# A change to a kernel

A Trainium2 kernel in raw Bass. Each change is traced through the code before it is run; then its result is given, and at the end why.

## The inputs

From the reference program:

~~~python
kernel_name = 'mk_macaron_d1_jaxref_r4_c71fda'
_drawn_inputs = setup_inputs
def setup_inputs(seed: int=0):
    np.random.seed(seed)
    _w = jnp.asarray
    def _L0_attn_setup():
        import jax, jax.numpy as jnp
        import numpy as np
        D_MODEL = 256
        key = jax.random.key(seed)
        kx, kq, kk, kv, ko = jax.random.split(key, 5)
        s = 1.0 / np.sqrt(D_MODEL)
        return {'x': jax.random.normal(kx, (4, 1024, D_MODEL), dtype=jnp.float32), 'W_q': jax.random.normal(kq, (D_MODEL, D_MODEL), dtype=jnp.float32) * s, 'W_k': jax.random.normal(kk, (D_MODEL, D_MODEL), dtype=jnp.float32) * s, 'W_v': jax.random.normal(kv, (D_MODEL, D_MODEL), dtype=jnp.float32) * s, 'W_o': jax.random.normal(ko, (D_MODEL, D_MODEL), dtype=jnp.float32) * s}
    _L0_attn_in = _L0_attn_setup()
    def _L0_ffn_setup():
        import jax, jax.numpy as jnp
        import numpy as np
        B, S, H, FF, E = (4, 1024, 256, 1024, 8)
        EPS = 1e-05
        key = jax.random.key(seed)
        ks = jax.random.split(key, 8)
        std = 0.02
        return {'x': jax.random.normal(ks[0], (B, S, H), jnp.float32), 'norm_weight': jnp.ones((H,), jnp.float32), 'router_w': jax.random.normal(ks[1], (E, H), jnp.float32) * std, 'router_b': jnp.zeros((E,), jnp.float32), 'fc1_w': jax.random.normal(ks[2], (E, FF, H), jnp.float32) * std, 'fc1_b': jnp.zeros((E, FF), jnp.float32), 'fc2_w': jax.random.normal(ks[3], (E, H, FF), jnp.float32) * std, 'fc2_b': jnp.zeros((E, H), jnp.float32)}
    _L0_ffn_in = _L0_ffn_setup()
    _d = {'L0_attn_x': _L0_attn_in['x'], 'L0_attn_W_q': _L0_attn_in['W_q'], 'L0_attn_W_k': _L0_attn_in['W_k'], 'L0_attn_W_v': _L0_attn_in['W_v'], 'L0_attn_W_o': _L0_attn_in['W_o'], 'L0_ffn_norm_weight': _L0_ffn_in['norm_weight'], 'L0_ffn_router_w': _L0_ffn_in['router_w'], 'L0_ffn_router_b': _L0_ffn_in['router_b'], 'L0_ffn_fc1_w': _L0_ffn_in['fc1_w'], 'L0_ffn_fc1_b': _L0_ffn_in['fc1_b'], 'L0_ffn_fc2_w': _L0_ffn_in['fc2_w'], 'L0_ffn_fc2_b': _L0_ffn_in['fc2_b']}
    _x0 = _d['L0_attn_x']
    _d['L0_attn_x'] = jax.random.normal(jax.random.fold_in(jax.random.key(seed), 1), (32, 512, 256), dtype=_x0.dtype)
    del _x0
    return _d
def setup_inputs(seed=0):
    import zlib
    import numpy as np
    out = dict(_drawn_inputs(seed))
    spreads = {'L0_ffn_norm_weight': (1.0, 0.2),
     'L0_ffn_router_b': (0.0, 0.525),
     'L0_ffn_fc1_b': (0.0, 0.276),
     'L0_ffn_fc2_b': (0.0, 0.1)}
    factors = {}
    for name, (base, spread) in spreads.items():
        noise = np.random.default_rng([zlib.crc32(name.encode()), seed]).standard_normal(out[name].shape)
        drawn = base * np.exp(spread * noise) if base else spread * noise
        out[name] = jnp.asarray(drawn.astype(out[name].dtype))
    for name, factor in factors.items():
        out[name] = (out[name] * factor).astype(out[name].dtype)
    return out
~~~

## The kernel

This version passes the check below. Parts that the changes do not touch are left out, as marked.

~~~python
from contextlib import ExitStack
import concourse.bass as bass
from concourse import mybir
from concourse.alu_op_type import AluOpType as ALU
F32 = mybir.dt.float32
F16 = mybir.dt.float16
BF16 = mybir.dt.bfloat16
I32 = mybir.dt.int32
U32 = mybir.dt.uint32
U16 = mybir.dt.uint16
I16 = mybir.dt.int16
ACT = mybir.ActivationFunctionType
# ... lines 13 to 15 left out
        self.engine, self.sem, self.n = engine, sem, 0
# ... lines 17 to 21 left out
    def link(self, instruction):
        self.done(instruction)
        self.sync()
# ... lines 25 to 27 left out
def macaron(nc, x, wq, wk, wv, wo, wo_t, norm_w, router_t, router_b, fc1_t, fc1_b, fc2_t, fc2_b, out):
    P = 128
    B, S, D = x.shape
    T = B * S
    NE, _, FF = fc1_t.shape
    CAP = T // NE
    NT = T // P
    KD = D // P
    KF = FF // P
    TG = S // P
    NG = T // S
    NC = CAP // S
    SLOTS = CAP // P
    FC1 = (2, 3, 7)
    EPS = 1e-5
    WS = 64.0
    HS = 16.0
    YS = WS * HS
    SCORE = 1.0 / (D ** 0.5 * WS)
    XS = 16.0
    BITS = 30
    ROUNDS = ((BITS - 16) // 2, 8)
    SEARCH = sum(ROUNDS)
    OPENS = (0, ROUNDS[0])
    UNITS = [4.0 ** (n - 1 - i) for n in ROUNDS for i in range(n)]
    KEYS = T * NE // P
    FOLD = 64
# ... lines 55 to 58 left out
    RING = 4
    WIDE = 8
    YS_RING = 4
# ... lines 62 to 67 stand in the diff
    x1_d = nc.dram_tensor("x1_d", [T, D], F32).ap()
    z_d = nc.dram_tensor("z_d", [T, D], F32).ap()
    gate_d = nc.dram_tensor("gate_d", [NE * T, 1], F32).ap()
# ... lines 71 to 73 left out
    with ctx:
        def sb(name, shape, dt, stack=ctx):
            return stack.enter_context(nc.sbuf_tensor(name, shape, dt))
# ... lines 77 to 82 left out
        before = sb("before", [P, P], F32)
        before_h = sb("before_h", [P, P], F16)
        ones_h = sb("ones_h", [P, P], F16)
        apart = sb("apart", [P, P], I32)
        same_one = sb("same_one", [P, P], F16)
        same_neg = sb("same_neg", [P, P], F16)
        ahead_of = sb("ahead_of", [P, SEARCH, 3], F32)
        unit = sb("unit", [P, SEARCH, 3], F32)
        same_two = sb("same_two", [P, P], F16)
        iota_i = sb("iota_i", [P, P], I32)
        slot_row = sb("slot_row", [P, SLOTS * P], F16)
        slot_id = sb("slot_id", [P, SLOTS], F32)
# ... lines 95 to 102 stand in the diff
        eps_eps = sb("eps_eps", [P, 2, TG], F32)
        minus_one = sb("minus_one", [P, 2, TG], F32)
# ... lines 105 to 113 left out
        g_h = sb("g_h", [P, KD, D], F16)
        g_l = sb("g_l", [P, KD, D], F16)
        m_h = sb("m_h", [P, KD, D], F16)
        m_l = sb("m_l", [P, KD, D], F16)
# ... lines 118 to 134 left out
        zsx = sb("zsx", [P, 2, TG], F32)
        zbx = sb("zbx", [P, 2, TG], F32)
# ... lines 137 to 149 left out
        gate = sb("gate", [P, NE, P], F32, ffn)
# ... lines 151 to 167 left out
        xe = sb("xe", [P, 2, TG, D], F32, ffn)
        xs = sb("xs", [P, TG, 2, D], F16, ffn)
# ... lines 170 to 178 left out
        ys = sb("ys", [P, 2, TG, D], F32, shared)
        yb = sb("yb", [P, 2, TG, D], F32, shared)
        shared.close()
        rout = ExitStack()
        thr = sb("thr", [P, 1], I32, rout)
        cand = sb("cand", [P, 3], F32, rout)
# ... lines 185 to 191 stand in the diff
        passed = sb("passed", [P, 1], F32, rout)
        below_it = sb("below_it", [P, 1], F32, rout)
        found_f = sb("found_f", [P, 1], F32, rout)
        above_it = sb("above_it", [P, 1], F32, rout)
        over_it = sb("over_it", [P, 1], F32, rout)
        beyond = sb("beyond", [P, 1], F16, rout)
# ... lines 198 to 228 left out
        def bank(i):
            return ps[i // 2][:, i % 2, :]
# ... lines 231 to 234 left out
        s_gm, s_gmh = sem("s_gm"), sem("s_gmh")
# ... lines 236 to 248 left out
        s_gate, s_gate_d = sem("s_gate"), sem("s_gate_d")
        s_weight = [sem(f"s_weight{c}") for c in range(NC)]
        s_over, s_beyond = sem("s_over"), sem("s_beyond")
        s_cut, s_signs = sem("s_cut"), sem("s_signs")
        s_exp, s_pt, s_prr, s_cnt, s_sum, s_tot = (sem(n) for n in ("s_exp", "s_pt", "s_prr", "s_cnt", "s_sum", "s_tot"))
# ... lines 254 to 258 left out
        s_xsh, s_xsl = sem("s_xsh"), sem("s_xsl")
        s_h, s_gelu, s_hh, s_hl = sem("s_h"), sem("s_gelu"), sem("s_hh"), sem("s_hl")
        s_y, s_yb, s_ys = sem("s_y"), sem("s_yb"), sem("s_ys")
# ... lines 262 to 270 left out
        s_lows = sem("s_lows")
# ... lines 272 to 279 left out
            return len(SOFT[0]) * layer + b + 1
# ... lines 281 to 294 stand in the diff
            return 0 <= g < NG
# ... lines 296 to 310 left out
        def _(sp):
# ... lines 312 to 316 left out
            def attention_weights():
                for dst, src in ((wst[:, 0], wq.rearrange("(k p) e -> p k e", p=P)),
                                 (wst[:, 1], wk.rearrange("(k p) e -> p k e", p=P)),
                                 (wst[:, 2], wv.rearrange("(k p) e -> p k e", p=P)),
                                 (wst[:, 3], wo_t.rearrange("(k p) e -> p k e", p=P)),
                                 (wst[:, 4], wo.rearrange("(k p) e -> p k e", p=P))):
                    sp.dma_start(dst, src).then_inc(s_wst, 16)
# ... lines 324 to 332 left out
            def ffn_loads(layer):
                N0, E0 = layer * NC * NE, layer * NE
                LAST = NC * NE
                def w1_in(E):
                    wait(sp, s_w1, KD * E)
                    sp.dma_start(w1_st[:, :, :], fc1_t[E - E0].rearrange("(k p) f -> p k f", p=P)).then_inc(s_w1d, 16)
                def w2_in(E):
                    wait(sp, s_w2, 4 * E)
                    wait(sp, s_b2, E)
                    sp.dma_start(w2_st[:, :, :], fc2_t[E - E0].rearrange("(k p) d -> p k d", p=P)).then_inc(s_w2d, 16)
                    sp.dma_start(b2_st[:, :], fc2_b[E - E0].rearrange("(a d) -> a d", a=1).broadcast_to([P, D])).then_inc(s_b2d, 16)
                def columns(n):
                    wait(sp, s_h, KF * (n - 1))
                    for t in range(TG):
                        sp.wait_ge(s_xsl, TG * n + t + 1)
                        sp.dma_start_transpose(xt[:, n % 2, :, :, t * P:(t + 1) * P].rearrange("p h k s -> p (h k) s"),
                                               xs[:, t].rearrange("p h d -> p (h d)")).then_inc(s_xt[n % 2], 16)
                w1_in(E0)
                w2_in(E0)
                if layer == 0:
                    sp.dma_start(x1_d.rearrange("(a b) d -> a (b d)", b=8), xf.rearrange("(a b) d -> a (b d)", b=8)).then_inc(s_copy, 16)
                    sp.wait_ge(s_tp, KD * NG)
                    sp.wait_ge(s_mv, NG // 2)
                columns(N0)
                columns(N0 + 1)
# ... lines 358 to 367 stand in the diff
                        if n % NC == 2:
# ... lines 369 to 371 left out
            def x_in(c):
                wait(sp, s_x2, TG * (c - WIDE + 1))
                sp.dma_start(xa[:, c % WIDE, :, 0:D], group(x1_d, c)).then_inc(s_in[c % WIDE], 16)
            def turned_rows(z):
                sp.wait_ge(s_zrl, z + 1)
                wait(sp, s_s, TG * (z - 2))
# ... lines 378 to 380 left out
            def att_turn(c):
# ... lines 382 to 384 left out
                if on(r):
                    sp.wait_ge(s_x2, TG * (r + 1))
                    sp.dma_start(group(outf, r), x2[:, r % 2, :, 0:D]).then_inc(s_x2st[r % 2], 16)
# ... lines 388 to 410 left out
        def _(pool):
# ... lines 412 to 430 left out
            pool.affine_select(out=causal[:, :], in_=causal[:, :], compare_op=ALU.is_ge, fill=-1e30, base=0,
                               pattern=[[-1, P]], channel_multiplier=1)
# ... lines 433 to 444 stand in the diff
            pool.wait_ge(s_const, 1)
            for i, u in enumerate(UNITS):
                start = -0.5 if i in OPENS else -UNITS[i - 1]
# ... lines 448 to 463 left out
            def scan_turns(i):
                for w in range(WIDE // 2):
                    at, first_tile = 2 * w % RING, TG * (WIDE * i + 2 * w)
# ... lines 467 to 485 left out
            def ffn_rows(layer, rows, acc):
                N0, E0 = layer * NC * NE, layer * NE
                LAST = NC * NE
                def gather(n, t0=0, t1=TG):
                    E, c = divmod(n, NC)
                    pool.wait_ge(s_idx, n + 1)
                    wait(pool, s_xsl, TG * (n - 1))
                    pool.sem_inc(s_passed[0], 1)
                    for t in range(t0, t1):
                        k = TG * c + t
                        landed = s_first[t] if n == N0 else s_xe[n % 2]
                        pool.indirect_dma_start(xe[:, n % 2, t, :], None, rows,
                                                bass.IndirectOffsetOnAxis(ap=tok[:, E % 3, k:k + 1].bitcast(U32), axis=0)).then_inc(landed, 16)
                def weights(n):
                    E, c = divmod(n, NC)
                    pool.wait_ge(s_idx, n + 1)
                    wait(pool, s_ys, TG * NC * (E - 2))
                    pool.sem_inc(s_passed[0], 1)
                    for t in range(TG):
                        k = TG * c + t
                        pool.indirect_dma_start(weight[:, E % 3, k:k + 1], None, gate_d,
                                                bass.IndirectOffsetOnAxis(ap=gate_at[:, E % 3, k:k + 1].bitcast(U32), axis=0)).then_inc(s_weight[c], 16)
                def scatter(n, t0=0, t1=TG):
                    E, c = divmod(n, NC)
                    for t in range(t0, t1):
                        k = TG * c + t
                        if t == 0 or n >= N0 + LAST - 2:
                            pool.wait_ge(s_ys, TG * (n + 1) if n < N0 + LAST - 2 else TG * n + t + 1)
                            pool.sem_inc(s_passed[0], 1)
                        pool.indirect_dma_start(acc, bass.IndirectOffsetOnAxis(ap=tok[:, E % 3, k:k + 1].bitcast(U32), axis=0),
                                                scaled_rows(n)[:, t, :], None, compute_op=ALU.add).then_inc(s_sc[n % YS_RING], 16)
                def roots(n, t0=0, t1=TG):
                    if layer == 0:
                        pool.wait_ge(s_cx, n + 2 if t0 == 0 and n > 0 else (t1 * 2) // TG)
                        pool.tensor_tensor(zsx[:, n % 2, t0:t1], cx[:, t0:t1], minus_half[:, 0, t0:t1], ALU.pow).then_inc(s_zsx, 1)
                for u in range(2):
                    wait(pool, s_zst[u], 16 * (NG // 2) * layer)
                gather(N0)
                roots(N0, 0, TG // 2)
# ... lines 525 to 532 stand in the diff
                roots(N0 + 3)
                gates(layer)
# ... lines 535 to 553 stand in the diff
                        scatter(m - 1, 0, TG - 1)
                        row_low(0)
                        scatter(m - 1, TG - 1, TG)
                        first_factors(1)
                    elif layer == 0 and m == LAST:
                        scatter(m - 1, 0, 2)
# ... lines 560 to 566 stand in the diff
                pool.wait_ge(s_zrh, z + 1)
                pool.tensor_tensor(zr[:, :, 1, :], zz[:, z % 2], zr[:, :, 0, :], ALU.subtract).then_inc(s_zrl, 1)
# ... lines 569 to 601 left out
        def _(act):
            steps = Steps(act, s_act)
            def copy(dst, src, **kw):
                return act.activation(dst, src, ACT.Copy, **kw)
            act.wait_ge(s_small, 16 * 4)
            steps.link(copy(nws[:, :], nw[:, :], scale=WS))
# ... lines 608 to 619 stand in the diff
                    wait(act, s_lg, g - 2)
                copy(zt_h[:, g % 3, k, :], ps[g % 2][:, k, :], scale=XS).then_inc(s_th, 1)
            def low(g, k):
                act.wait_ge(s_rem, KD * g + (k + 1))
                copy(zt_l[:, g % 3, k, :], ps[g % 2][:, k, :], scale=XS).then_inc(s_tl, 1)
# ... lines 625 to 635 left out
            def route(layer):
# ... lines 637 to 640 left out
                for i in range(SEARCH):
                    key = top[:, :].bitcast(I16) if i < OPENS[1] else key_low[:, :]
                    if i == OPENS[1]:
                        act.wait_ge(s_over, layer + 1)
                        with nc.allow_low_precision(reason="sums of signs up to 1024 are exact in float16"):
                            act.activation(junk[:, 2, :], top[:, :].bitcast(I16), ACT.Sign, bias=over_it[:, :], scale=-1.0,
                                           accum_out=beyond[:, :]).then_inc(s_beyond, 1)
                    at = ahead_of[:, i, :] if i in OPENS else cand[:, :]
                    if i > 0:
# ... lines 650 to 655 stand in the diff
                for t in part:
                    last = act.activation(dst[:, t, :], src[:, t, 0:D], ACT.Identity, bias=zb[:, at, t:t + 1], scale=zs[:, zat, t:t + 1])
                return last
            def z_rows(z, half):
# ... lines 660 to 665 left out
            def z_high(z):
                act.wait_ge(s_z, z + 1)
                wait(act, s_zc, 16 * TG * z)
                copy(zr[:, :, 0, :], zz[:, z % 2]).then_inc(s_zrh, 1)
            def ffn(layer):
                N0, E0 = layer * NC * NE, layer * NE
                LAST = NC * NE
                def rows_hi(n):
# ... lines 674 to 676 left out
                    for t in range(TG):
                        if layer == 1 and n == N0:
                            act.wait_ge(s_first[t], 16 * (layer + 1))
                        if layer == 1:
# ... lines 681 to 688 stand in the diff
                        wait(act, s_y, TG * (n - 1))
                    act.wait_ge(s_h, KF * n + f + 1)
                    wait(act, s_hl, KF * n + f - (HF - 1))
                    act.activation(hf[:, f % HF, :], bank(FC1[f % 3]), ACT.Gelu, bias=b1[:, e, f:f + 1],
                                   scale=1.0 / WS).then_inc(s_gelu, 1)
                    act.wait_ge(s_gelu, KF * n + f + 1)
                    copy(hid_h[:, n % 2, f, :], hf[:, f % HF, :], scale=HS).then_inc(s_hh, 1)
                def w1_hi(E, k):
# ... lines 697 to 699 left out
                    copy(w1_h[:, E % 2, k, :], w1_st[:, k, :], scale=nws[:, k:k + 1]).then_inc(s_w1h, 1)
                def w2_hi(E, h):
# ... lines 702 to 704 left out
                    part = slice(h * KF // 4, (h + 1) * KF // 4)
                    copy(w2_h[:, E % 2, part, :], w2_st[:, part, :], scale=WS).then_inc(s_w2h, 1)
                def y_out(n, t):
# ... lines 708 to 713 left out
                    copy(scaled_rows(n)[:, t, :], yb[:, n % 2, t, :], scale=weight[:, E % 3, k:k + 1]).then_inc(s_ys, 1)
                act.activation(warm[:, :], nws[:, 0:1], ACT.Gelu)
                for k in range(KD):
# ... lines 717 to 724 stand in the diff
                    ahead, c = n // NC + 1, n % NC
                    for t in range(TG):
                        if m < LAST:
# ... lines 728 to 765 left out
            def att_turn(c):
                z, f, a, r = c - 1, c - 3, c - 4, c - 5
                def exponent(q):
# ... lines 769 to 772 left out
                    act.activation(pr[:, q, 0:P * (q + 1)], bank(q)[:, 0:P * (q + 1)], ACT.Exp,
                                   bias=nbias[:, q:q + 1], scale=SCORE, accum_out=rsum[:, a % 2, q:q + 1]).then_inc(s_prob, 1)
# ... lines 775 to 817 left out
        def _(dve):
            steps = Steps(dve, s_dve)
            link = steps.link
            def bc_j(ap):
                return ap.unsqueeze(2).broadcast_to([P, NE, P])
            dve.wait_ge(s_const, 1)
            dve.wait_ge(s_split, 1)
            link(dve.tensor_scalar(apart[:, :], apart[:, :], NE - 1, None, ALU.bitwise_and))
# ... lines 826 to 838 stand in the diff
                    for k in range(KD):
                        link(dve.scalar_tensor_tensor(r16[:, k, 0, :], bank(4)[:, 0:NE], -1.0 / D, rws[:, k, :], ALU.mult, ALU.add))
                    link(dve.tensor_copy(rw_hl[:, :, 0, :], r16[:, :, 0, :]))
                    last = dve.tensor_tensor(rw_hl[:, :, 1, :], r16[:, :, 0, :], rw_hl[:, :, 0, :], ALU.subtract)
# ... lines 843 to 847 left out
            def router_halves():
                dve.wait_ge(s_rrd, 3)
                link(dve.tensor_copy(r16_hl[:, :, 0], r16[:, :, :, :]))
                dve.tensor_tensor(r16_hl[:, :, 1], r16[:, :, :, :], r16_hl[:, :, 0], ALU.subtract)
# ... lines 852 to 872 left out
            def shares_from(layer, b):
                part = tiles_of(layer, b)
# ... lines 875 to 882 left out
            def shares(layer, b):
                part = tiles_of(layer, b)
# ... lines 885 to 908 left out
            def route(layer):
# ... lines 910 to 916 left out
                else:
# ... lines 918 to 922 left out
                    dve.tensor_copy(top[:, KEYED * P:KEYS], p_top[:, KEYED * P:KEYS]).then_inc(s_top, 1)
                dve.wait_ge(s_top, 2 * layer + 1)
# ... lines 925 to 935 stand in the diff
                            steps.done(dve.tensor_scalar(above_it[:, :], at[:, 0:1], 1.0 - UNITS[rounds], None, ALU.add))
                        else:
# ... lines 938 to 949 stand in the diff
                            dve.wait_ge(s_cut, (SEARCH - 1) * layer + rounds)
                    if part == 0:
                        dve.scalar_tensor_tensor(over_it[:, :], passed[:, :], UNITS[rounds - 1], above_it[:, :], ALU.mult, ALU.add).then_inc(s_over, 1)
                        link(dve.scalar_tensor_tensor(found_f[:, :], passed[:, :], UNITS[rounds - 1], below_it[:, :], ALU.mult, ALU.add))
                        lows = flat(ps[1][:, :, :]).bitcast(U16).rearrange("p (n two) -> p n two", two=2)[:, :, 0]
                        dve.scalar_tensor_tensor(key_low[:, :], top[:, :].bitcast(I16), found_f[:, :], lows, ALU.is_equal, ALU.mult).then_inc(s_cut, 1)
                        steps.done(dve.tensor_scalar(thr[:, :], found_f[:, :], 65536.0, None, ALU.mult))
                        dve.wait_ge(s_cut, (SEARCH - 1) * layer + rounds)
# ... lines 958 to 988 left out
            def choice_2(layer):
                link(dve.tensor_tensor(equal[:, rest, :], p_r[:, rest, :], wide(thr_b[:, rest]), ALU.is_equal))
# ... lines 991 to 1006 left out
            def choice_7(layer):
                link(dve.tensor_tensor_scan(flat(scan[:, rest, :]), flat(equal[:, rest, :]), flat(equal[:, rest, :]), 0.0, ALU.add, ALU.bypass))
                link(dve.tensor_copy(prev[:, 2:NE], scan[:, 1:NE - 1, P - 1]))
                dve.tensor_tensor(n_mask[:, rest], scan[:, rest, P - 1], prev[:, rest], ALU.subtract).then_inc(s_aux, 1)
# ... lines 1011 to 1018 left out
            def gate_scale(layer):
                dve.wait_ge(s_gsum, layer + 1)
                link(dve.tensor_reduce(ginv[:, :], gate[:, :, :].rearrange("p e t -> p t e"), AX.X, ALU.add))
                link(dve.tensor_scalar(ginv[:, :], ginv[:, :], 1e-9, None, ALU.max))
                link(dve.reciprocal(ginv[:, :], ginv[:, :]))
                dve.tensor_scalar(ginv[:, :], ginv[:, :], 0.5 / YS, None, ALU.mult).then_inc(s_ginv, 1)
# ... lines 1025 to 1032 left out
            def count_slots(e, E, q):
                dve.wait_ge(s_pick, NC * E + q + 1)
                for j in range(SLOTS // NC):
                    k = q * (SLOTS // NC) + j
                    steps.done(dve.tensor_scalar(seen[:, j, 0:P - 1], bank(6)[:, j * P:j * P + P - 1], slot_id[:, k:k + 1], 0.0,
                                                 ALU.is_le, ALU.add, accum_out=found[:, k:k + 1]))
                steps.sync()
                part = slice(q * (SLOTS // NC), (q + 1) * (SLOTS // NC))
                dve.tensor_tensor(tok_f[:, part], found[:, part], bank(6).rearrange("p (j n) -> p j n", n=P)[:, :, P - 1],
                                  ALU.add).then_inc(s_seen, 1)
                if q == 0:
                    for u in range(YS_RING):
                        wait(dve, s_sc[u], 16 * TG * (NC // YS_RING) * (E - 2))
                    for c in range(NC):
                        wait(dve, s_weight[c], 16 * TG * (E - 2))
                dve.wait_ge(s_seen, NC * E + q + 1)
                dve.tensor_copy(tok[:, E % 3, part], tok_f[:, part])
                dve.tensor_scalar(gate_at[:, E % 3, part], tok_f[:, part], first_row[:, e, :], None, ALU.add).then_inc(s_idx, 1)
# ... lines 1051 to 1054 left out
            def ffn(layer):
                N0, E0 = layer * NC * NE, layer * NE
                LAST = NC * NE
# ... lines 1058 to 1071 left out
                def rows_shift(n, t0=0, t1=TG):
                    if layer == 0:
# ... lines 1074 to 1080 stand in the diff
                        steps.sync()
                    for t in range(t0, t1):
                        dve.wait_ge(s_xsh, TG * n + t + 1)
                        dve.tensor_tensor(xs[:, t, 1, :], xe[:, n % 2, t, :], xs[:, t, 0, :], ALU.subtract).then_inc(s_xsl, 1)
                def hidden_lo(n, f):
                    dve.wait_ge(s_hh, KF * n + f + 1)
                    dve.scalar_tensor_tensor(hid_l[:, n % 2, f, :], hf[:, f % HF, :], HS, hid_h[:, n % 2, f, :],
                                             ALU.mult, ALU.subtract).then_inc(s_hl, 1)
                def w1_lo(E, k):
                    dve.wait_ge(s_w1h, KD * E + k + 1)
                    dve.scalar_tensor_tensor(w1_l[:, E % 2, k, :], w1_st[:, k, :], nws[:, k:k + 1], w1_h[:, E % 2, k, :],
                                             ALU.mult, ALU.subtract).then_inc(s_w1, 1)
                def b2_rows(E):
                    dve.wait_ge(s_b2d, 16 * (E + 1))
                    dve.tensor_scalar(b2_now[:, E % 2], b2_st[:, :], YS, None, ALU.mult).then_inc(s_b2, 1)
# ... lines 1096 to 1101 left out
                def w2_lo(E, h):
                    dve.wait_ge(s_w2h, 4 * E + h + 1)
                    part = slice(h * KF // 4, (h + 1) * KF // 4)
# ... lines 1105 to 1130 stand in the diff
                count_slots(0, E0, 0)
                w1_lo(E0, 0)
                tiles(0, E0, 1, NC)
                count_slots(0, E0, 1)
# ... lines 1135 to 1159 stand in the diff
                    ahead, c = n // NC + 1, n % NC
                    more = ahead < E0 + NE
                    if more and c == 0 and m > 0:
                        tiles(ahead - E0, ahead, 0, 1)
                    for t in range(TG):
# ... lines 1165 to 1169 left out
                        if t == 0 and m + 1 < LAST:
                            rows_shift(n + 1)
# ... lines 1172 to 1178 stand in the diff
                                tiles(ahead - E0, ahead, 1, NC)
                            if m >= NC and c < 2 and t % 2 == 1:
                                count_slots(ahead - E0, ahead, 2 * c + t // 2)
# ... lines 1182 to 1193 left out
            def lo_half(ready, n, dst, hi, done, k):
                dve.wait_ge(ready, KD * n + (k + 1))
                dve.tensor_tensor(dst[:, k, :], bank(4 + k), hi[:, k, :], ALU.subtract).then_inc(done, 1)
            def v_lo(n, h):
                dve.wait_ge(s_vh, KD * n + (h + 1))
                part = slice(2 * h, 2 * h + 2)
# ... lines 1200 to 1281 left out
        def _(pe):
# ... lines 1283 to 1288 left out
            def attention_weights(n, m):
                a, c, b = ((0, 1, 4), (2, 3, 5))[n]
                pe.wait_ge(s_wst, 16 * 5)
                for k in range(KD):
                    last = pe.matmul(bank(b)[:, m * D:(m + 1) * D], wst[:, a, k, m * P:(m + 1) * P], wst[:, c, k, :],
                                     start=(k == 0), stop=(k == KD - 1))
                last.then_inc(s_gm, 1)
# ... lines 1296 to 1346 left out
            def route(layer):
# ... lines 1348 to 1357 left out
                for e in range(NE):
# ... lines 1359 to 1376 stand in the diff
                    for k in range(0 if busy or i == SEARCH - 1 else KEEP + TURN if i == OPENS[1] - 1 else KEEP):
                        pe.matmul(bank(4 if layer == 1 else 5 if i < 2 else 1), before_h[:, :], slot_row[:, 0:4 * P], start=True, stop=True)
                    if layer == 0 and 2 <= i < 2 + 2 * KD:
                        attention_weights((i - 2) // KD, (i - 2) % KD)
# ... lines 1381 to 1397 left out
            def ffn(layer):
                N0, E0 = layer * NC * NE, layer * NE
                LAST = NC * NE
                def fc1(n, f):
                    E = n // NC
# ... lines 1403 to 1411 left out
                def fc2(n, t):
# ... lines 1413 to 1419 stand in the diff
                    wait(pe, s_yb, TG * n + t - 1)
                    dst = bank(4 + t % 2)[:, 0:D]
                    for f in range(KF):
                        cols = slice(t * P, (t + 1) * P)
# ... lines 1424 to 1441 left out
                for m in range(LAST + 1):
                    n = N0 + m
                    ahead, c = n // NC + 1, n % NC
                    for t in range(TG):
                        if m < LAST:
                            fc1(n, 2 * t)
                            fc1(n, 2 * t + 1)
                        if m >= 1:
# ... lines 1450 to 1458 stand in the diff
                        if 2 <= m < NC and t % 2 == 0:
                            pick(E0 + 1, 2 * (m - 2) + t // 2)
            route(0)
            ffn(0)
            def scores(a, v, q):
# ... lines 1464 to 1466 left out
                dst = bank(q)[:, 0:P * (q + 1)]
# ... lines 1468 to 1579 left out
~~~

## The check

Each version is built for the chip and then run in the instruction-level simulator with its race detector on. The run must end, and the outputs must be finite and agree with the reference within bounds. A version can fail by a data race, a semaphore race, a deadlock, NaN or inf, wrong values, a read of memory that it has not written, or a refusal by the build. The simulator fills memory that was never written with NaN and refuses most reads of bytes that still belong to an earlier tile.

## Change 1, to the kernel above

~~~diff
--- before.py
+++ after.py
@@ -62,6 +62,8 @@
     SOFT = (((0, 10), (10, 20), (20, 28), (28, 32)), ((0, 16), (16, 24), (24, 28), (28, 32)))
     SOON = (22, 30, 34)
     KEYED = NT // PER - 1
+    LOWS = (8, 10, 11, 13)
+    NORMED = (2, 3)
     assert KD == 2 and TG == 4 and NC == 4 and PER * NE == P and NT == P
     xf = x.rearrange("b s d -> (b s) d")
     outf = out.rearrange("b s d -> (b s) d")
@@ -95,8 +97,7 @@
         first_row = sb("first_row", [P, NE, 1], F32)
         tile_at = sb("tile_at", [P, NE], F32)
         one_two_three = sb("one_two_three", [P, 3], F32)
-        limits = sb("limits", [P, 3], F32)
-        limits_low = sb("limits_low", [P, 3], F32)
+        goals = sb("goals", [P, 2, 2 * FOLD + 3], F16)
         part_i = sb("part_i", [P, 1], I32)
         minus_half = sb("minus_half", [P, 2, TG], F32)
         one_eps = sb("one_eps", [P, 2, TG], F32)
@@ -185,7 +186,6 @@
         sel = sb("sel", [P, 3], F32, rout)
         masks = sb("masks", [P, 2, NE * P], F16, rout)
         got = sb("got", [P, 3], F32, rout)
-        short = sb("short", [P, 3], F32, rout)
         signs = sb("signs", [P, 3], F16, rout)
         junk_a = sb("junk_a", [P, NE * P], BF16, rout)
         next3 = sb("next3", [P, 3], F32, rout)
@@ -281,14 +281,18 @@
         def tiles_of(layer, b):
             lo, hi = SOFT[layer][b]
             return slice(lo * TG, hi * TG)
+        LATE = 23
         def scaled(m, t):
-            if m >= 5:
-                return [(m - 1, t)]
-            return {(2, 3): [(0, 0), (0, 1), (0, 2), (0, 3)], (3, 0): [(1, 0), (1, 1)], (3, 1): [(1, 2), (1, 3)],
-                    (4, 0): [(2, 0), (2, 1)], (4, 1): [(2, 2), (2, 3)], (4, 2): [(3, 0), (3, 1)],
-                    (4, 3): [(3, 2), (3, 3)]}.get((m, t), [])
+            if m < 3:
+                return []
+            if m == 3:
+                return [(t // 2, 2 * (t % 2)), (t // 2, 2 * (t % 2) + 1)]
+            return [(m - 2, t)] if m < LATE else [(m - 2, t), (m - 1, t)] if m == LATE else [(m - 1, t)]
+        def weighted(m):
+            return [m - 1] if m < LATE - 3 else [m - 1, m] if m == LATE - 3 else [m]
         def scattered(m):
-            return {2: [0], 3: [1], 4: [2], 5: [3], 6: [4, 5]}.get(m, [m - 1])
+            lag = 4 if m < 13 else 3 if m < 18 else 2 if m <= LATE else 1
+            return [m - lag, m - lag + 1] if m in (12, 17, LATE) else [m - lag]
         def scaled_rows(n):
             return (ys if n % YS_RING < 2 else ys_more)[:, n % 2]
         def on(g):
@@ -358,10 +362,11 @@
                 w1_in(E0 + 1)
                 columns(N0 + 2)
                 w2_in(E0 + 1)
-                sp.wait_ge(s_gate, layer + 1)
-                sp.dma_start(gate_d.rearrange("(e t p) a -> t e (p a)", e=NE, p=P), gate[:, :, :]).then_inc(s_gate_d, 16)
                 for m in range(1, LAST):
                     n, ahead = N0 + m, (N0 + m) // NC + 2
+                    if m == 2:
+                        sp.wait_ge(s_gate, layer + 1)
+                        sp.dma_start(gate_d.rearrange("(e t p) a -> t e (p a)", e=NE, p=P), gate[:, :, :]).then_inc(s_gate_d, 16)
                     if 3 <= m + 1 < LAST:
                         columns(n + 1)
                     if ahead < E0 + NE:
@@ -433,12 +438,13 @@
             steps.link(pool.affine_select(out=before[:, :], in_=before[:, :], compare_op=ALU.is_gt, fill=0.0, base=0,
                                           pattern=[[1, P]], channel_multiplier=-1))
             pool.iota(apart[:, :], pattern=[[1, P]], base=P, channel_multiplier=-1)
-            pool.memset(limits[:, 0:1], float(2 * CAP))
-            pool.memset(limits[:, 1:2], float(2 * CAP))
-            pool.memset(limits[:, 2:3], float(2 * CAP - T))
-            pool.memset(limits_low[:, 0:1], float(2 * CAP - T))
-            pool.memset(limits_low[:, 1:2], float(2 * CAP - T))
-            pool.memset(limits_low[:, 2:3], float(2 * CAP - 2 * T))
+            steps.link(pool.memset(goals[:, :, :], 0.0))
+            pool.memset(goals[:, 0, 0:1], -2.0 * CAP / P)
+            pool.memset(goals[:, 0, FOLD:FOLD + 1], -2.0 * CAP / P)
+            pool.memset(goals[:, 0, 2 * FOLD + 2:2 * FOLD + 3], (T - 2.0 * CAP) / P)
+            pool.memset(goals[:, 1, 0:1], (T - 2.0 * CAP) / P)
+            pool.memset(goals[:, 1, FOLD:FOLD + 1], (T - 2.0 * CAP) / P)
+            pool.memset(goals[:, 1, 2 * FOLD + 2:2 * FOLD + 3], (2.0 * T - 2.0 * CAP) / P)
             pool.tensor_copy(before_h[:, :], before[:, :])
             pool.memset(ones_h[:, :], 1.0)
             pool.tensor_copy(one_two_three[:, :], iota_i[:, 1:4]).then_inc(s_const, 1)
@@ -525,8 +531,9 @@
                 gather(N0 + 1, 0, TG // 2)
                 roots(N0, TG // 2, TG)
                 gather(N0 + 1, TG // 2, TG)
+                gather(N0 + 2, 0, TG // 2)
                 roots(N0 + 1)
-                gather(N0 + 2)
+                gather(N0 + 2, TG // 2, TG)
                 roots(N0 + 2)
                 gather(N0 + 3)
                 chosen(layer)
@@ -535,19 +542,28 @@
                 gather(N0 + 4)
                 pool.wait_ge(s_gate_d, 16 * (layer + 1))
                 weights(N0)
+                roots(N0 + 4)
                 weights(N0 + 1)
+                gather(N0 + 5)
+                weights(N0 + 2)
+                roots(N0 + 5)
                 pool.wait_ge(s_copy, 16)
                 for u in range(2):
                     wait(pool, s_x2st[u], 16 * (NG // 2) * layer)
-                for m in range(2, LAST + 1):
-                    if 4 <= m and m + 2 < LAST:
+                for m in range(4, LAST + 1):
+                    if m + 2 < LAST:
                         gather(N0 + m + 2)
-                    if m < LAST:
-                        weights(N0 + m)
-                    if m + 2 < LAST:
+                    late = m >= 12
+                    if not late:
+                        for n in scattered(m):
+                            scatter(N0 + n)
+                        if m + 2 < LAST:
+                            roots(N0 + m + 2)
+                    for n in weighted(m):
+                        if n < LAST:
+                            weights(N0 + n)
+                    if late and m + 2 < LAST:
                         roots(N0 + m + 2)
-                    if m == 2:
-                        gather(N0 + 5)
                     if layer == 0 and m == LAST - 2:
                         first_factors(0)
                     if layer == 0 and m == LAST - 1:
@@ -560,7 +576,7 @@
                         row_low(1)
                         first_factors(2)
                         scatter(m - 1, 2, TG)
-                    else:
+                    elif late:
                         for n in scattered(m):
                             scatter(N0 + n)
             def row_low(z):
@@ -608,12 +624,9 @@
             for k in range(KD):
                 last = copy(rws[:, k, :], rw[:, k, :], scale=nws[:, k:k + 1])
             last.then_inc(s_split, 1)
-            def attention_weights():
-                act.wait_ge(s_gm, 2 * KD)
-                for n, dst in enumerate((g_h, m_h)):
-                    for k in range(KD):
-                        last = copy(dst[:, k, :], bank(4 + n)[:, k * D:(k + 1) * D], scale=WS)
-                last.then_inc(s_gmh, 1)
+            def attention_weights(n, k):
+                act.wait_ge(s_gm, KD * (n + 1))
+                copy((g_h, m_h)[n][:, k, :], bank(4 + n)[:, k * D:(k + 1) * D], scale=WS).then_inc(s_gmh, 1)
             def high(g, k):
                 act.wait_ge(s_tp, KD * g + (k + 1))
                 if k == 0:
@@ -650,6 +663,8 @@
                         act.wait_ge(s_cut, (SEARCH - 1) * layer + i)
                     with nc.allow_low_precision(reason="sums of signs up to 1024 are exact in float16"):
                         act.activation(junk_a[:, :], key, ACT.Sign, bias=at[:, 2:3], scale=-1.0, accum_out=signs[:, 2:3]).then_inc(s_signs, 1)
+                    if layer == 0 and 6 <= i < 6 + 2 * KD:
+                        attention_weights((i - 6) // KD, (i - 6) % KD)
                     if i == 2:
                         copy(flat(p_r[:, :, :]), flat(ps[0][:, :, :])).then_inc(s_prr, 1)
             def rows(dst, src, at, zat, part):
@@ -681,8 +696,10 @@
                             copy(xs[:, t, 0, :], xe[:, n % 2, t, :]).then_inc(s_xsh, 1)
                         else:
                             act.wait_ge(s_zbx, n + 2 if n > 0 else 2 * t // TG + 1)
-                            act.activation(xs[:, t, 0, :], xe[:, n % 2, t, :], ACT.Identity, bias=zbx[:, n % 2, t:t + 1],
-                                           scale=zsx[:, n % 2, t:t + 1]).then_inc(s_xsh, 1)
+                            for dst in (xs[:, t, 0, :], xe[:, n % 2, t, :])[0:2 if n in NORMED else 1]:
+                                last = act.activation(dst, xe[:, n % 2, t, :], ACT.Identity, bias=zbx[:, n % 2, t:t + 1],
+                                                      scale=zsx[:, n % 2, t:t + 1])
+                            last.then_inc(s_xsh, 1)
                 def gelu(n, f):
                     e = n // NC - E0
                     if f == 0:
@@ -717,8 +734,6 @@
                     w1_hi(E0, k)
                 for h in range(4):
                     w2_hi(E0, h)
-                if layer == 0:
-                    attention_weights()
                 rows_hi(N0)
                 for m in range(LAST + 1):
                     n = N0 + m
@@ -826,13 +841,11 @@
             link(dve.tensor_scalar(same_one[:, :], apart[:, :], 0.0, None, ALU.is_equal))
             link(dve.tensor_scalar(same_two[:, :], same_one[:, :], 2.0, None, ALU.mult))
             link(dve.tensor_scalar(same_neg[:, :], same_one[:, :], -1.0, None, ALU.mult))
-            def attention_weights():
-                dve.wait_ge(s_gmh, 1)
-                for n, (lo, hi) in enumerate(((g_l, g_h), (m_l, m_h))):
-                    for k in range(KD):
-                        last = dve.scalar_tensor_tensor(lo[:, k, :], bank(4 + n)[:, k * D:(k + 1) * D], WS, hi[:, k, :],
-                                                        ALU.mult, ALU.subtract)
-                last.then_inc(s_lows, 1)
+            def attention_weights(n, k):
+                dve.wait_ge(s_gmh, KD * (n + 1))
+                lo, hi = ((g_l, g_h), (m_l, m_h))[n]
+                dve.scalar_tensor_tensor(lo[:, k, :], bank(4 + n)[:, k * D:(k + 1) * D], WS, hi[:, k, :],
+                                         ALU.mult, ALU.subtract).then_inc(s_lows, 1)
             def router_columns(step):
                 dve.wait_ge(s_rr, step)
                 if step == 1:
@@ -925,11 +938,12 @@
                 rounds = 0
                 for part in range(2):
                     ranked = top[:, :].bitcast(I16) if part == 0 else key_low[:, :]
-                    least = limits if part == 0 else limits_low
                     for i in range(ROUNDS[part]):
                         at = ahead_of[:, rounds, :] if i == 0 else cand[:, :]
                         for j in range(2):
-                            dve.tensor_scalar(masks[:, j, :], ranked, at[:, j:j + 1], None, ALU.is_ge).then_inc(s_cnt, 1)
+                            for h in range(2):
+                                half = slice(h * KEYS // 2, (h + 1) * KEYS // 2)
+                                dve.tensor_scalar(masks[:, j, half], ranked[:, half], at[:, j:j + 1], None, ALU.is_ge).then_inc(s_cnt, 1)
                         final = i == ROUNDS[part] - 1
                         if final:
                             steps.done(dve.tensor_scalar(below_it[:, :], at[:, 0:1], 0.5 - UNITS[rounds], None, ALU.add))
@@ -938,12 +952,13 @@
                             steps.done(dve.tensor_scalar(next3[:, :], ahead_of[:, rounds + 1, :], at[:, 0:1], None, ALU.add))
                         if layer == 0 and rounds in (9, 12):
                             router_columns(rounds // 3 - 1)
+                        if layer == 0 and rounds in LOWS:
+                            attention_weights(LOWS.index(rounds) // KD, LOWS.index(rounds) % KD)
                         rounds += 1
                         dve.wait_ge(s_sum, SEARCH * layer + rounds)
                         link(dve.tensor_reduce(got[:, 0:2], bank(6)[:, 0:2 * FOLD].rearrange("p (j n) -> p j n", n=FOLD), AX.X, ALU.add))
-                        link(dve.tensor_tensor(short[:, :], least[:, :], got[:, :], ALU.subtract))
                         dve.wait_ge(s_tot, SEARCH * layer + rounds)
-                        link(dve.scalar_tensor_tensor(sel[:, :], bank(7)[:, 0:3], 1.0, short[:, :], ALU.mult, ALU.is_ge, accum_out=passed[:, :]))
+                        link(dve.scalar_tensor_tensor(sel[:, :], bank(7)[:, 0:3], -1.0, got[:, :], ALU.mult, ALU.is_le, accum_out=passed[:, :]))
                         if not final:
                             dve.scalar_tensor_tensor(cand[:, :], unit[:, rounds - 1, :], passed[:, :], next3[:, :],
                                                      ALU.mult, ALU.add).then_inc(s_cut, 1)
@@ -1074,7 +1089,7 @@
                         dve.wait_ge(s_zsx, n + 2 if n > 0 else 2 * t1 // TG)
                         dve.scalar_tensor_tensor(zbx[:, n % 2, t0:t1], mvx[:, t0:t1, 0], -1.0, zsx[:, n % 2, t0:t1], ALU.mult, ALU.mult).then_inc(s_zbx, 1)
                 def rows_lo(n, t0=0, t1=TG):
-                    if layer == 0:
+                    if layer == 0 and n not in NORMED:
                         for t in range(t0, t1):
                             dve.wait_ge(s_xsh, TG * n + t + 1)
                             steps.done(dve.tensor_scalar(xe[:, n % 2, t, :], xe[:, n % 2, t, :], zsx[:, n % 2, t:t + 1], zbx[:, n % 2, t:t + 1], ALU.mult, ALU.add))
@@ -1105,26 +1120,27 @@
                     dve.scalar_tensor_tensor(flat(w2_l[:, E % 2, part, :]), flat(w2_st[:, part, :]), WS, flat(w2_h[:, E % 2, part, :]),
                                              ALU.mult, ALU.subtract).then_inc(s_w2, 1)
                 def first_turns(m, t):
-                    if (m, t) == (0, 0):
+                    if (m, t) == (0, 1):
+                        choice_2(layer)
+                    if (m, t) == (0, 3):
                         choice_3(layer)
-                    if (m, t) == (0, 2):
                         choice_4(layer)
-                    if (m, t) == (0, 3):
+                    if (m, t) == (1, 0):
                         count_slots(0, E0, 3)
-                    if (m, t) == (1, 0):
+                    if (m, t) == (1, 1):
                         choice_5(layer)
-                    if (m, t) == (1, 1):
                         choice_6(layer)
                     if (m, t) == (1, 2):
+                        choice_7(layer)
                         rows_stats(E0 * NC + 3)
-                        gate_scale(layer)
-                        choice_7(layer)
                     if (m, t) == (1, 3):
                         choice_8(layer)
                         tiles(1, E0 + 1, 0, 1)
+                        gate_scale(layer)
                     if (m, t) == (2, 0):
+                        count_slots(1, E0 + 1, 0)
                         tiles(1, E0 + 1, 1, NC)
-                    if m >= 2 and t % 2 == 1:
+                    if m >= 2 and t % 2 == 1 and (m, t) != (2, 1):
                         count_slots(1, E0 + 1, 2 * (m - 2) + t // 2)
                 first_choice(layer)
                 tiles(0, E0, 0, 1)
@@ -1135,25 +1151,20 @@
                 rows_stats(N0, 0, 2)
                 if layer == 0:
                     w1_lo(E0, 1)
+                    router_halves()
                 rows_shift(N0, 0, 2)
                 rows_stats(N0, 2, TG)
                 rows_lo(N0, 0, 2)
                 if layer == 1:
                     w1_lo(E0, 1)
+                b2_rows(E0)
                 rows_shift(N0, 2, TG)
-                if layer == 0:
-                    b2_rows(E0)
                 rows_lo(N0, 2, TG)
-                if layer == 1:
-                    b2_rows(E0)
+                count_slots(0, E0, 2)
                 choice_1(layer)
-                count_slots(0, E0, 2)
+                w2_lo(E0, 0)
                 rows_stats(N0 + 1)
-                if layer == 0:
-                    router_halves()
-                    attention_weights()
-                choice_2(layer)
-                for h in range(4):
+                for h in range(1, 4):
                     w2_lo(E0, h)
                 for m in range(LAST + 1):
                     n = N0 + m
@@ -1172,7 +1183,7 @@
                             rows_lo(n + 1)
                         if m < NC:
                             first_turns(m, t)
-                        if t == 3 and m + 2 < LAST and m != 1:
+                        if t == (3 if m < NC else 2) and m + 2 < LAST and m != 1:
                             rows_stats(n + 2)
                         if more:
                             if m >= NC and (c, t) == (0, 0):
@@ -1359,18 +1370,26 @@
                     last = pe.transpose(ps[0][:, e // 4, (e % 4) * P:(e % 4 + 1) * P], logits[:, :, e], ident[:, :])
                 last.then_inc(s_pt, 1)
                 for i in range(SEARCH):
+                    part = 1 if i >= OPENS[1] else 0
+                    if i == 0:
+                        pe.wait_ge(s_cnt, 4 * SEARCH * layer + 1)
+                    else:
+                        pe.wait_ge(s_cut, (SEARCH - 1) * layer + i)
+                    pe.matmul(bank(6)[:, 0:2 * FOLD], ones_h[:, :], goals[:, part, 0:2 * FOLD], start=True, stop=False, skip_group_check=True)
+                    pe.matmul(bank(7)[:, 0:3], ones_h[:, :], goals[:, part, 2 * FOLD:2 * FOLD + 3], start=True, stop=False)
                     for j in range(2):
-                        pe.wait_ge(s_cnt, 2 * (SEARCH * layer + i) + j + 1)
-                        for k in range(KEYS // FOLD):
-                            last = pe.matmul(bank(6)[:, j * FOLD:(j + 1) * FOLD], same_two[:, :], masks[:, j, k * FOLD:(k + 1) * FOLD],
-                                             start=(j == 0 and k == 0), stop=(k == KEYS // FOLD - 1), skip_group_check=True)
+                        for h in range(2):
+                            pe.wait_ge(s_cnt, 4 * (SEARCH * layer + i) + 2 * j + h + 1)
+                            for k in range(h * KEYS // FOLD // 2, (h + 1) * KEYS // FOLD // 2):
+                                last = pe.matmul(bank(6)[:, j * FOLD:(j + 1) * FOLD], same_two[:, :], masks[:, j, k * FOLD:(k + 1) * FOLD],
+                                                 start=False, stop=(k == KEYS // FOLD - 1), skip_group_check=True)
                     last.then_inc(s_sum, 1)
                     if i == OPENS[1]:
                         pe.wait_ge(s_beyond, layer + 1)
                     if i >= OPENS[1]:
-                        pe.matmul(bank(7)[:, 0:3], same_neg[:, :], beyond[:, :].broadcast_to([P, 3]), start=True, stop=False)
+                        pe.matmul(bank(7)[:, 0:3], same_neg[:, :], beyond[:, :].broadcast_to([P, 3]), start=False, stop=False)
                     pe.wait_ge(s_signs, SEARCH * layer + i + 1)
-                    pe.matmul(bank(7)[:, 0:3], same_neg[:, :], signs[:, :], start=(i < OPENS[1]), stop=True).then_inc(s_tot, 1)
+                    pe.matmul(bank(7)[:, 0:3], same_neg[:, :], signs[:, :], start=False, stop=True).then_inc(s_tot, 1)
                     if layer == 0 and i == 2 + 2 * KD:
                         pe.wait_ge(s_prr, 1)
                     busy = layer == 0 and (2 <= i < 2 + 2 * KD or i in (7, 10))
@@ -1413,7 +1432,7 @@
                     E = n // NC
                     if t == 0:
                         if n == 0:
-                            pe.wait_ge(s_lows, 1)
+                            pe.wait_ge(s_lows, 2 * KD)
                         pe.wait_ge(s_hl, KF * (n + 1))
                         if n % NC == 0:
                             pe.wait_ge(s_w2, 4 * (E + 1))
@@ -1450,9 +1469,9 @@
                             fc2(n - 1, t)
                         if NC <= m and ahead < E0 + NE and c < 2 and t % 2 == 0:
                             pick(ahead, 2 * c + t // 2)
-                        if (m, t) == (0, 1):
+                        if (m, t) == (0, 3):
                             pick(E0, 3)
-                        if (m, t) == (1, 0):
+                        if (m, t) == (1, 1):
                             other_limits(layer)
                         if (m, t) == (1, 3):
                             other_places(layer)
~~~

### Trace

1. The diff, hunk by hunk.
- Constants: `LOWS` and `NORMED` are added.
- SBUF: fp16 `goals` [P,2,131] replaces `limits` and `limits_low`; `short` goes.
- Schedules: `scaled` and `scattered` are rewritten and `weighted` is added, with `LATE = 23`.
- SP: the `gate_d` store moves to m == 2.
- Pool: memsets of `goals`; gathers, roots, weights and scatters are reordered.
- ACT: `attention_weights(n, k)` moves to search rounds 6 to 9 (banks 4/5, `s_gmh` per piece); `xe` is normalised in place for chunks 2 and 3.
- DVE: half masks (`s_cnt` four per round), lows at `LOWS`, a new `sel` formula, choices moved, `rows_stats` at t = 2 in later turns.
- PE: `goals` matmuls start banks 6 and 7; `s_lows` wait of 4; `pick` and `other_limits` moved.

2. Threshold arithmetic. T = 16384, CAP = 2048, P = 128. The goals are -32, 96 and 224, all exact in fp16, and `ones_h` sums them to -4096, 12288 and 28672. Old part 0 test: tot >= 4096 - got. New test: -bank7 <= got, where got already carries -4096; the same. Column 2 carries T - 2·CAP in bank 7, which matches `limits[:, 2]` negated. Part 1 is 12288 and 28672, the negated `limits_low`. Equivalent, given that `got[:, 2]` is zero as the old formula also required.

3. Are the earlier writes to banks 6 and 7 ordered? Round i > 0 has `pe.wait_ge(s_cut, (SEARCH - 1) * layer + i)`. DVE raises `s_cut` after `sel` has read bank 7 and `got` has read bank 6. ROUNDS is (7, 8), SEARCH is 15, and there are 6 + 1 + 7 = 14 cuts per layer, so the indices fit. For i = 0 the wait is on `s_cnt` 60·layer + 1, the first half mask. Bank 7 is now written before `s_signs`; which instruction read it last before the route is in lines left out. No fault is shown there.

4. Half masks. KEYS = 1024, halves 0:512 and 512:1024; k runs 0 to 7 and 8 to 15 with waits 4·(15·layer + i) + 2j + h + 1. Each j, h meets its own mask. DVE overwrites masks only after `s_sum`. Closed.

5. Does ACT read banks 4/5 too early? PE fills bank 4 at i = 2, 3 and bank 5 at i = 4, 5, with `s_gm` 1 to 4. ACT at i = 6, 7 waits for 2, at i = 8, 9 for 4. At i = 6 PE may still be writing bank 5 while ACT reads bank 4: different banks. DVE rounds 8 and 10 wait `s_gmh` 2 and read bank 4 while ACT reads bank 5; rounds 11 and 13 wait 4. The two products fill all 512 columns of each bank and the old code read them after the search, so router steps 2 and 3 cannot write there. Keep-warm matmuls of layer 0 use bank 1 from i = 6. `pe.wait_ge(s_lows, 2 * KD)` guards the reuse of bank 4. Closed.

6. `NORMED`. For n = 2, 3 in layer 0, ACT writes `xs` from `xe`, then `xe` from `xe`; the increment is on the last. DVE skips its own normalisation and `s_xsh` guards its subtraction. Same positions are read and written. Closed.

7. First turns: is there a cycle? `count_slots(0, E0, 3)` at (1,0) follows `pick(E0, 3)` at PE (0,3). `gather(N0 + 3)` waits `s_idx` 4 from it, then `rows_stats(3)` at (1,2) uses it. Pool's `roots(N0 + 3)` then `gates` waits on `gate_scale` at (1,3). SP stores at m = 2 and `weights(0)` follows; ACT needs it at (3,0). `gather(N0 + 4)` needs `s_idx` 5 from (2,0), and `gather(N0 + 5)` needs 6 from (2,3). No cycle appears in printed lines.

8. Coverage of `weighted`: 0, 1, 2 first, m = 4 gives 3, m = 19 gives 18, m = 20 gives [19, 20], m = 21 gives 21. ACT needs chunk m - 2 at m below 23 and chunk 22 at 23; both are issued in time.

9. Coverage of `scattered`: m = 4 gives 0, m = 11 gives 7, m = 12 gives [8, 9], m = 13 gives 10, m = 16 gives 13, m = 17 gives [14, 15], m = 18 gives 16, m = 22 gives 20, m = 23 gives [21, 22], m = 24 gives 23. Every chunk is covered once. `count_slots` for expert 3 at m = 8 waits `s_sc` 64; scatter(3) is issued at Pool m = 7. No deadlock.

10. Does each scatter's wait still mean its rows exist? The guard is `pool.wait_ge(s_ys, TG * (n + 1) ...)`, issued only at t == 0 for n < 30. It takes the increments of `s_ys` to come in chunk order. In `scaled`, m = 3 gives (0,0),(0,1) / (0,2),(0,3) / (1,0),(1,1) / (1,2),(1,3): in order. m = 4 gives (2,t); m = 22 gives (20,t), ending at 84 in layer 0. In order so far.

11. m = 23 returns `[(m - 2, t), (m - 1, t)]` per turn: (21,0),(22,0) take `s_ys` to 86; (21,1),(22,1) to 88; (21,2),(22,2) to 90; (21,3),(22,3) to 92. `scatter(21)` waits for 4·22 = 88. That is met when tiles 2 and 3 of chunk 21 have not been scaled. The four scatters then read `scaled_rows(21)[:, 0..3]`, which is `ys[:, 1]` (21 % 4 = 1). ACT's `copy(scaled_rows(n)[:, t, :], ...)` for t = 2 and 3 is not ordered before them.

12. Could another Pool wait supply the order? At m = 23, Pool runs `gather(25)`, `weights(23)`, `roots(25)`, then `scatter(21)`. `gather(25)` waits for `s_xsl` 96, rows of chunk 23. `weights(23)` waits for `s_idx` 24 and old `s_ys`. `roots(25)` waits for `s_cx` 27, from `rows_stats(25)`, now at DVE turn t = 2, so it can at most cover ACT up to turn 2; tile (21,3) is scaled in turn 3. In layer 1 `roots` does nothing. The loop line on ACT that calls `scaled` is left out, but the function is keyed by (m, t), so its increments follow that order. `scatter(22)` waits 92, which comes after the whole turn, and itself is sound, but it is issued after `scatter(21)`.

13. Are rings otherwise safe? Chunk 22 scaled at m = 23 reuses the slot of 18, scattered at m = 20. For m = 4 to 24, `yb` of chunk m - 1 replaces that of m - 3, scaled at m - 1. These hold, so the fault is confined to chunk 21 of each layer.

14. Weighing: search, bank and choice changes close on their semaphores as far as printed. The count at m = 23 does not: an indirect DMA reads `ys` tiles 2 and 3 with nothing ordering ACT's writes before it. The missing order holds on every schedule, at least for tile 3, so the race detector should report it before values are compared. Forecast: data race on `ys` between `scatter(21)` and `y_out(21, 3)`.

Verdict before the run: it fails with a data race (chance of passing: 9 in 100).

### Result

The version failed with a data race.

~~~text
RaceCondition: Single-core race (core 0)
READ(ys) without proper synchronization with prior op WRITE(ys) which is Activation instruction #776, but this READ is only synchronized with Activation instructions through #775. The current op is SDMA packets on SWDGE queue 0 (qPoolDynamic) engines 0,1,2,3,4,5,6,7,8,9,10,11,12,13,14,15 (#286 on engine 0).
Prior Instruction I-7195 : ACT Activation wait:S[s_yb]>=87 out=[dt.float32@ys_set+1536:[[2048, 128], [1, 256]]] in=[dt.float32@yb_set+1536:[[2048, 128], [1, 256]], 0, dt.float32@weight_set+38:[[48, 128], [1, 1]], 0] func=ActivationFunctionType.Copy  update:S[s_ys]++1
Current Instruction I-2593 :  PL DMACopy out=[dt.float32@x1_d_set:[[256, 16384], [1, 256]]] in=[dt.float32@ys_set+1536:[[2048, 128], [1, 256]], dt.uint32@tok_set+38:[[48, 128], [1, 1]], R[Pool_last_index_2591]] queue=qPoolDynamic mode=Copy oob_is_err=True cce_op=AluOpType.add single_packet=False ant_dge_precooked=False  update:S[s_sc1]+=16
~~~

## Trying a fix

Step 11 found it: `s_yb` >= 87, `weight_set+38` and `ys_set+1536` in the prior instruction all mean chunk 21, tile 2, one of the two scaled after `s_ys` can reach 88. The repair makes `scaled` finish chunk 21 before chunk 22 at `LATE`.

~~~diff
--- before.py
+++ after.py
@@ -288,5 +288,5 @@
             if m == 3:
                 return [(t // 2, 2 * (t % 2)), (t // 2, 2 * (t % 2) + 1)]
-            return [(m - 2, t)] if m < LATE else [(m - 2, t), (m - 1, t)] if m == LATE else [(m - 1, t)]
+            return [(m - 2, t)] if m < LATE else [(m - 2 + t // 2, 2 * (t % 2) + i) for i in range(2)] if m == LATE else [(m - 1, t)]
         def weighted(m):
             return [m - 1] if m < LATE - 3 else [m - 1, m] if m == LATE - 3 else [m]
~~~

Turns 0 and 1 of m = 23 now scale chunk 21, so 88 means its four tiles; turns 2 and 3 scale chunk 22 and end at 92. `fc2` makes tile (22, t) in turn t, so no tile is scaled before the turn that produces it, and weights for both chunks are issued by m = 22. Totals and storage stay the same. Left-out waits in `y_out`, and layer 1, which the stopped run may not have reached, are the remaining risk. Chance of passing: 81 in 100.

The patched version passed the check.

The pass confirms the repair: 88 on `s_ys` once more means all of chunk 21; the patched version was not run on a chip. The patch cures the fault without an added wait. It gives up only the pairing of both chunks in each turn of m = 23: tiles 0 and 1 of chunk 22 now wait for turn 2, and tile 2 for turn 3. The other two-chunk turn, m = 3, was already in order.

## Why change 1 failed

The deciding rule, that a count must mean the rows it guards, comes from the code. Before the change `scaled` returned chunks strictly in order, which protected the single wait. A chip would be exposed too: no printed line orders the DMA's read otherwise. An early read would add the slot's old rows, those of chunk 17, into `x1_d`. A chip was not run.

The trace in hindsight. The forecast of a data race was right. Step 11 decided it, and its counts 86, 88, 90 and 92 recount correctly.

Step 14 names the pair `scatter(21)` and `y_out(21, 3)`; the message names tile (21,2). Tile 3 was unordered as well.

The result settles the doubt of step 12 in layer 0: `roots(25)` does not cover the copy of tile (21,2), since ordering ends at #775.

Step 3 leaves the last earlier reader of bank 7 to left-out lines. Step 5's "router steps 2 and 3 cannot write there" is inferred, because their lines are left out. Step 7 relies on the left-out `gates`, and step 11 on the left-out ACT loop line. The patched version's pass shows no fault at any of them.

To carry over. When a change interleaves two chunks whose completions raise one counter, check that each `TG * (n + 1)` wait still implies every tile of chunk n, above all at the turn where the lag changes. Where it does not, put the increments back in chunk order or wait for a count that does imply those tiles.
